# Feed-forward down projection: how the queued down-projection and finishing steps obtain their residual and accumulator tiles across the two token passes

A Trainium2 kernel in Tile, reviewed for correctness before it was run.

## The reference

~~~python
import numpy as np
import jax
import jax.numpy as jnp
def _softmax(x, axis=-1):
    return jax.nn.softmax(x, axis=axis)
def _gelu(x):
    return jax.nn.gelu(x, approximate=True)
def _silu(x):
    return jax.nn.silu(x)
def _sigmoid(x):
    return jax.nn.sigmoid(x)
def _layernorm(x, axis=-1, eps=1e-05):
    m = jnp.mean(x, axis=axis, keepdims=True)
    v = jnp.var(x, axis=axis, keepdims=True)
    return (x - m) / jnp.sqrt(v + eps)
def _scatter_add(tgt, idx, src, axis=0):
    return tgt.at[idx].add(src)
def _segment_sum(src, seg, n):
    return jax.ops.segment_sum(src, seg, n)
kernel_name = 'mk_decoder_preln_d1_seqx_r4_f31d9e'
def setup_inputs(seed: int=0):
    np.random.seed(seed)
    _w = jnp.asarray
    def _rec_inputs():
        import jax
        import jax.numpy as jnp
        _rk = jax.random.key(seed)
        x = -0.0003929 + 0.9999 * jax.random.normal(jax.random.fold_in(_rk, 1), (16, 128, 1024), jnp.float32)
        _lenS = 128 - jax.random.randint(jax.random.fold_in(_rk, 7), (16,), 0, max(1, 128 // 4) + 1, jnp.int32)
        _lenS2 = 128 - jax.random.randint(jax.random.fold_in(_rk, 8), (16,), 0, max(1, 128 // 4) + 1, jnp.int32)
        _ctx_4096P = jax.random.normal(jax.random.fold_in(_rk, 11), (16, 16, 1024), jnp.float32)
        _ctx_4096c = jax.random.dirichlet(jax.random.fold_in(_rk, 511), 0.3 * jnp.ones((16,), jnp.float32), (16, 128))
        _ctx_4096t = jnp.einsum('bsk,bkd->bsd', _ctx_4096c, _ctx_4096P)
        _ctx_4096t = _ctx_4096t * jax.lax.rsqrt(jnp.mean(jnp.square(_ctx_4096t)) + 1e-12) * 0.953939
        ctx_4096 = 2.81802e-05 + 1.00001 * (_ctx_4096t + 0.3 * jax.random.normal(jax.random.fold_in(_rk, 611), (16, 128, 1024), jnp.float32))
        return (x, ctx_4096)
    x, ctx_4096 = _rec_inputs()
    def _L0_attn_setup():
        import jax, jax.numpy as jnp
        import numpy as np
        H = 1024
        D = H // 4
        key = jax.random.key(seed)
        k1, k2, k3, k4, k5 = jax.random.split(key, 5)
        x = jax.random.normal(k1, (4, 1024, H), dtype=jnp.float32)
        s_in = 1.0 / np.sqrt(H)
        Wqkv = jax.random.normal(k2, (H, 3 * D), dtype=jnp.float32) * s_in
        bqkv = jax.random.normal(k3, (3 * D,), dtype=jnp.float32) * 0.01
        Wo = jax.random.normal(k4, (D, H), dtype=jnp.float32) * (1.0 / np.sqrt(D))
        bo = jax.random.normal(k5, (H,), dtype=jnp.float32) * 0.01
        return {'x': x, 'Wqkv': Wqkv, 'bqkv': bqkv, 'Wo': Wo, 'bo': bo}
    _L0_attn_all = _L0_attn_setup()
    _L0_attn_in = {k: v for k, v in _L0_attn_all.items() if k in ('Wqkv', 'bqkv', 'Wo', 'bo')}
    del _L0_attn_all
    def _L0_xattn_setup():
        import jax, jax.numpy as jnp
        import numpy as np
        DIM = 128
        HEADS = 8
        DIM_HEAD = 64
        HIDDEN = HEADS * DIM_HEAD
        SCALE = DIM_HEAD ** (-0.5)
        key = jax.random.key(seed)
        ks = jax.random.split(key, 9)
        b, n = (8, 1024)
        std = 1.0 / np.sqrt(DIM)
        return {'q': jax.random.normal(ks[0], (b, DIM, n), jnp.float32), 'k': jax.random.normal(ks[1], (b, DIM, n), jnp.float32), 'v': jax.random.normal(ks[2], (b, DIM, n), jnp.float32), 'Wq': jax.random.normal(ks[3], (HIDDEN, DIM), jnp.float32) * std, 'Wk': jax.random.normal(ks[4], (HIDDEN, DIM), jnp.float32) * std, 'Wv': jax.random.normal(ks[5], (HIDDEN, DIM), jnp.float32) * std, 'Wo': jax.random.normal(ks[6], (DIM, HIDDEN), jnp.float32) * (1.0 / np.sqrt(HIDDEN)), 'bo': jax.random.normal(ks[7], (DIM,), jnp.float32) * 0.01, 'g': jnp.ones((1, DIM, 1), jnp.float32)}
    _L0_xattn_all = _L0_xattn_setup()
    _L0_xattn_in = {k: v for k, v in _L0_xattn_all.items() if k in ('Wq', 'Wk', 'Wv', 'Wo', 'bo', 'g')}
    del _L0_xattn_all
    def _L0_ffn_setup():
        import jax, jax.numpy as jnp
        import numpy as np
        GROUP = 64
        def dequantize(W_q, scale, zero):
            out, half = W_q.shape
            hi = W_q >> 4 & 15
            lo = W_q & 15
            w = jnp.stack([hi, lo], axis=-1).reshape(out, half * 2).astype(scale.dtype)
            w = w.reshape(out, -1, GROUP)
            w = (w - zero[:, :, None]) * scale[:, :, None]
            return w.reshape(out, half * 2)
        key = jax.random.key(seed)
        ks = jax.random.split(key, 10)
        hidden, inter = (1024, 2752)
        B, S = (4, 256)
        x = jax.random.normal(ks[0], (B, S, hidden), dtype=jnp.float32)
        gate_Wq = jax.random.randint(ks[1], (inter, hidden // 2), 0, 64, dtype=jnp.int32)
        up_Wq = jax.random.randint(ks[2], (inter, hidden // 2), 0, 64, dtype=jnp.int32)
        down_Wq = jax.random.randint(ks[3], (hidden, inter // 2), 0, 64, dtype=jnp.int32)
        gate_scale = jax.random.uniform(ks[4], (inter, hidden // GROUP)) * 0.01 + 0.0001
        gate_zero = jax.random.uniform(ks[5], (inter, hidden // GROUP)) * 15.0
        up_scale = jax.random.uniform(ks[6], (inter, hidden // GROUP)) * 0.01 + 0.0001
        up_zero = jax.random.uniform(ks[7], (inter, hidden // GROUP)) * 15.0
        down_scale = jax.random.uniform(ks[8], (hidden, inter // GROUP)) * 0.01 + 0.0001
        down_zero = jax.random.uniform(ks[9], (hidden, inter // GROUP)) * 15.0
        return {'x': x, 'gate_Wq': gate_Wq, 'up_Wq': up_Wq, 'down_Wq': down_Wq, 'gate_scale': gate_scale, 'gate_zero': gate_zero, 'up_scale': up_scale, 'up_zero': up_zero, 'down_scale': down_scale, 'down_zero': down_zero}
    _L0_ffn_all = _L0_ffn_setup()
    _L0_ffn_in = {k: v for k, v in _L0_ffn_all.items() if k in ('gate_Wq', 'up_Wq', 'down_Wq', 'gate_scale', 'gate_zero', 'up_scale', 'up_zero', 'down_scale', 'down_zero')}
    del _L0_ffn_all
    return {'x': x, 'ctx_4096': ctx_4096, 'L0_attn_Wqkv': _L0_attn_in['Wqkv'], 'L0_attn_bqkv': _L0_attn_in['bqkv'], 'L0_attn_Wo': _L0_attn_in['Wo'], 'L0_attn_bo': _L0_attn_in['bo'], 'L0_xattn_Wq': _L0_xattn_in['Wq'], 'L0_xattn_Wk': _L0_xattn_in['Wk'], 'L0_xattn_Wv': _L0_xattn_in['Wv'], 'L0_xattn_Wo': _L0_xattn_in['Wo'], 'L0_xattn_bo': _L0_xattn_in['bo'], 'L0_xattn_g': _L0_xattn_in['g'], 'L0_ffn_gate_Wq': _L0_ffn_in['gate_Wq'], 'L0_ffn_up_Wq': _L0_ffn_in['up_Wq'], 'L0_ffn_down_Wq': _L0_ffn_in['down_Wq'], 'L0_ffn_gate_scale': _L0_ffn_in['gate_scale'], 'L0_ffn_gate_zero': _L0_ffn_in['gate_zero'], 'L0_ffn_up_scale': _L0_ffn_in['up_scale'], 'L0_ffn_up_zero': _L0_ffn_in['up_zero'], 'L0_ffn_down_scale': _L0_ffn_in['down_scale'], 'L0_ffn_down_zero': _L0_ffn_in['down_zero']}
def reference(x, ctx_4096, L0_attn_Wqkv, L0_attn_bqkv, L0_attn_Wo, L0_attn_bo, L0_xattn_Wq, L0_xattn_Wk, L0_xattn_Wv, L0_xattn_Wo, L0_xattn_bo, L0_xattn_g, L0_ffn_gate_Wq, L0_ffn_up_Wq, L0_ffn_down_Wq, L0_ffn_gate_scale, L0_ffn_gate_zero, L0_ffn_up_scale, L0_ffn_up_zero, L0_ffn_down_scale, L0_ffn_down_zero):
    import jax
    import jax.numpy as jnp
    def _L0_attn_ref(x, Wqkv, bqkv, Wo, bo):
        import jax, jax.numpy as jnp
        import numpy as np
        H = 1024
        D = H // 4
        B, S, C = x.shape
        d = C // 4
        qkv = jnp.einsum('bsc,cf->bsf', x, Wqkv) + bqkv
        qkv = qkv.reshape(B, S, 3, d)
        q, k, v = (qkv[:, :, 0], qkv[:, :, 1], qkv[:, :, 2])
        scale = 1.0 / jnp.sqrt(jnp.float32(d)).astype(x.dtype)
        attn = jnp.einsum('bqd,bkd->bqk', q, k) * scale
        attn = jax.nn.softmax(attn, axis=-1)
        out = jnp.einsum('bqk,bkd->bqd', attn, v)
        return jnp.einsum('bqd,dc->bqc', out, Wo) + bo
    def _L0_xattn_ref(q, k, v, Wq, Wk, Wv, Wo, bo, g):
        import jax, jax.numpy as jnp
        import numpy as np
        DIM = 128
        HEADS = 8
        DIM_HEAD = 64
        HIDDEN = HEADS * DIM_HEAD
        SCALE = DIM_HEAD ** (-0.5)
        b = q.shape[0]
        qh = jnp.einsum('bcn,oc->bon', q, Wq).reshape(b, HEADS, DIM_HEAD, -1)
        kh = jnp.einsum('bcn,oc->bon', k, Wk).reshape(b, HEADS, DIM_HEAD, -1)
        vh = jnp.einsum('bcn,oc->bon', v, Wv).reshape(b, HEADS, DIM_HEAD, -1)
        qh = jax.nn.softmax(qh, axis=-2) * SCALE
        kh = jax.nn.softmax(kh, axis=-1)
        context = jnp.einsum('bhdn,bhen->bhde', kh, vh)
        out = jnp.einsum('bhde,bhdn->bhen', context, qh)
        out = out.reshape(b, HIDDEN, -1)
        out = jnp.einsum('bcn,oc->bon', out, Wo) + bo[None, :, None]
        norm = jnp.maximum(jnp.sqrt(jnp.sum(out * out, axis=1, keepdims=True)), 1e-12)
        return out / norm * g * np.sqrt(DIM)
    def _L0_ffn_ref(x, gate_Wq, up_Wq, down_Wq, gate_scale, gate_zero, up_scale, up_zero, down_scale, down_zero):
        import jax, jax.numpy as jnp
        import numpy as np
        GROUP = 64
        def dequantize(W_q, scale, zero):
            out, half = W_q.shape
            hi = W_q >> 4 & 15
            lo = W_q & 15
            w = jnp.stack([hi, lo], axis=-1).reshape(out, half * 2).astype(scale.dtype)
            w = w.reshape(out, -1, GROUP)
            w = (w - zero[:, :, None]) * scale[:, :, None]
            return w.reshape(out, half * 2)
        Wg = dequantize(gate_Wq, gate_scale, gate_zero)
        Wu = dequantize(up_Wq, up_scale, up_zero)
        Wd = dequantize(down_Wq, down_scale, down_zero)
        g = jnp.einsum('bsh,ih->bsi', x, Wg)
        u = jnp.einsum('bsh,ih->bsi', x, Wu)
        h = jax.nn.silu(g) * u
        return jnp.einsum('bsi,hi->bsh', h, Wd)
    x = x + _L0_attn_ref(_layernorm(x, axis=-1), L0_attn_Wqkv, L0_attn_bqkv, L0_attn_Wo, L0_attn_bo)
    x = x + _L0_xattn_ref(_layernorm(x, axis=-1), ctx_4096, ctx_4096, L0_xattn_Wq, L0_xattn_Wk, L0_xattn_Wv, L0_xattn_Wo, L0_xattn_bo, L0_xattn_g)
    x = x + _L0_ffn_ref(_layernorm(x, axis=-1), L0_ffn_gate_Wq, L0_ffn_up_Wq, L0_ffn_down_Wq, L0_ffn_gate_scale, L0_ffn_gate_zero, L0_ffn_up_scale, L0_ffn_up_zero, L0_ffn_down_scale, L0_ffn_down_zero)
    return x
~~~

## The kernel before

This version read memory that it had not written, or went out of bounds:

~~~text
RuntimeError: Attempt to read data for sbuf tensor R0_10089 (id: 1849) accessed memory that's potentially conflicting with
  - R0_7719 (line 651, id: 1407)
~~~

~~~python
import math
from collections import deque
from contextlib import ExitStack
import concourse.bass as bass
import concourse.tile as tile
from concourse import mybir
from concourse.bass import ds, ts
from concourse.masks import make_identity
from concourse._compat import with_exitstack
F32 = mybir.dt.float32
I32 = mybir.dt.int32
AF = mybir.ActivationFunctionType
ALU = mybir.AluOpType
AX = mybir.AxisListType
PSUM = bass.MemoryType.PSUM
P = 128
B, S, C = 16, 128, 1024
DH = C // 4
HEADS, DIM_HEAD = 8, 64
HIDDEN = HEADS * DIM_HEAD
INTER = 2752
GROUP = 64
EPS = 1e-5
CC = C // P
NB = C // P
TB = 512
BPT = TB // S
NT = B // BPT
JC = C // 2 // P
HB = B // 2
GATE = (1, 5, 6, 7, 2, 3, 4)
DOWN = (1, 2, 6, 5, 3, 7, 4)
BLOCKS = [(b * 2 * P, min(P, (INTER - b * 2 * P) // 2)) for b in range(-(-INTER // (2 * P)))]
@with_exitstack
def decoder_layer(
    ctx: ExitStack,
    tc: tile.TileContext,
    x: bass.AP,
    cx: bass.AP,
    cxt: bass.AP,
    wqkv: bass.AP,
    bqk: bass.AP,
    bv: bass.AP,
    wo: bass.AP,
    bo: bass.AP,
    xwq: bass.AP,
    xwk: bass.AP,
    xwv: bass.AP,
    xwo: bass.AP,
    xbo: bass.AP,
    xg: bass.AP,
    gq: bass.AP,
    gsz: bass.AP,
    uq: bass.AP,
    usz: bass.AP,
    dq: bass.AP,
    dsz: bass.AP,
    out: bass.AP,
):
    nc = tc.nc
    const = ctx.enter_context(tc.tile_pool(name="const", bufs=1))
    xres = ctx.enter_context(tc.tile_pool(name="xres", bufs=1))
    stat = ctx.enter_context(tc.tile_pool(name="stat", bufs=1))
    small = ctx.enter_context(tc.tile_pool(name="small", bufs=4))
    ident = const.tile([P, P], F32, name="ident")
    make_identity(nc, ident)
    eps = const.tile([P, 1], F32, name="eps")
    nc.vector.memset(eps, EPS)
    X = [xres.tile([P, C], F32, name=f"X{b}", tag=f"X{b}") for b in range(HB)]
    late = ExitStack()
    xlate = late.enter_context(tc.tile_pool(name="xlate", bufs=1, side="right"))
    X += [xlate.tile([P, C], F32, name=f"X{b}", tag=f"X{b}") for b in range(HB, B)]
    mv = stat.tile([P, B, 2], F32, name="mv")
    rstd = stat.tile([P, B], F32, name="rstd")
    def row_stats(b):
        st = small.tile([P, 2, 6], F32, name="bnst")
        for h in range(2):
            nc.vector.bn_stats(st[:, h, :], X[b][:, ts(h, 512)])
        nc.vector.bn_aggr(mv[:, b, :], st)
    def row_rstd(b0, n):
        r = rstd[:, ds(b0, n)]
        nc.scalar.activation(r, mv[:, ds(b0, n), 1], AF.Sqrt, bias=eps)
        nc.vector.reciprocal(r, r)
    def normalise(dst, src, b):
        nc.vector.tensor_scalar(
            dst, src, mv[:, b, 0:1], rstd[:, b : b + 1], ALU.subtract, ALU.mult
        )
    pprep = late.enter_context(tc.tile_pool(name="p_w", bufs=8, side="right"))
    praw = late.enter_context(tc.tile_pool(name="p_raw", bufs=2, side="right"))
    psz = late.enter_context(tc.tile_pool(name="p_sz", bufs=1, side="right"))
    dram = ctx.enter_context(tc.tile_pool(name="wdram", bufs=1, space=bass.MemoryType.DRAM))
    wprep = {}
    def load_raw(blk, mat, s):
        start, w = BLOCKS[blk]
        if mat == "d":
            raw = praw.tile([P, 512], I32, name="raw")[:w]
            nc.sync.dma_start(raw, dq[ds(start // 2, w), ts(s, 512)])
            sz = psz.tile([P, 2, 512], F32, name="sz")[:w]
            for g in range(w // 32):
                row = dsz[start // GROUP + g, ts(s, 1024)].rearrange("(t f) -> t f", t=2)
                nc.sync.dma_start(sz[ts(g, 32)], row.partition_broadcast(32))
            return raw, sz[:, 0, :], sz[:, 1, :]
        q, szs = (gq, gsz) if mat == "g" else (uq, usz)
        off = start + s * w
        raw = praw.tile([P, 512], I32, name="raw")[:, : JC * w]
        raw = raw.rearrange("p (j f) -> p j f", j=JC)
        nc.sync.dma_start(raw, q[:, ds(off, w)].rearrange("(jc p) f -> p jc f", p=P))
        sz = psz.tile([P, 2, 512], F32, name="sz").rearrange("p t f -> p (t f)")
        sz = sz[:, : JC * 2 * w].rearrange("p (j f) -> p j f", j=JC)
        for g in range(4):
            rows = szs[:, ds(2 * off, 2 * w)].rearrange("(jc g) f -> g jc f", g=4)
            nc.sync.dma_start(sz[ts(g, 32)], rows[g].partition_broadcast(32))
        return raw, sz[:, :, :w], sz[:, :, w:]
    def prepare():
        for blk, (start, w) in enumerate(BLOCKS):
            for mat in "gud":
                size = [w, 512] if mat == "d" else [P, JC * w]
                def new():
                    return pprep.tile([P, 512], F32, name="pw")[: size[0], : size[1]]
                def shaped(t):
                    return t if mat == "d" else t.rearrange("p (j f) -> p j f", j=JC)
                A = {}
                for s in range(2):
                    raw, scale, zero = load_raw(blk, mat, s)
                    for n, ops in enumerate(
                        (
                            (4, 15, ALU.logical_shift_right, ALU.bitwise_and),
                            (15, None, ALU.bitwise_and),
                        )
                    ):
                        nib = praw.tile([P, 512], I32, name="nib")[: size[0], : size[1]]
                        nib = shaped(nib)
                        nc.vector.tensor_scalar(nib, raw, *ops)
                        a = A[(n, s) if mat == "d" else (s, n)] = new()
                        nc.scalar.copy(shaped(a), nib)
                        nc.gpsimd.tensor_tensor(shaped(a), shaped(a), zero, ALU.subtract)
                        nc.gpsimd.tensor_tensor(shaped(a), shaped(a), scale, ALU.mult)
                    yield
                out = wprep[blk, mat] = dram.tile(
                    [7, *size], F32, name=f"w{mat}{blk}", tag=f"w{mat}{blk}"
                )
                at = {q: i for i, q in enumerate(DOWN if mat == "d" else GATE)}
                def store(q, t):
                    nc.sync.dma_start(out[at[q]], t)
                def comb(a, b, op):
                    t = new()
                    nc.gpsimd.tensor_tensor(t, a, b, op)
                    return t
                store(1, A[0, 0])
                if mat == "d":
                    t1 = comb(A[0, 1], A[0, 0], ALU.subtract)
                    store(5, t1)
                    t2 = comb(A[1, 1], t1, ALU.subtract)
                    store(6, t2)
                    store(7, comb(A[1, 1], A[0, 1], ALU.subtract))
                    store(3, A[1, 1])
                    store(4, comb(A[1, 0], t2, ALU.subtract))
                    store(2, A[1, 0])
                else:
                    s1 = comb(A[1, 0], A[1, 1], ALU.add)
                    store(5, s1)
                    s2 = comb(s1, A[0, 0], ALU.subtract)
                    store(6, s2)
                    store(7, comb(A[0, 0], A[1, 0], ALU.subtract))
                    store(4, A[1, 1])
                    store(3, comb(A[0, 1], s2, ALU.subtract))
                    store(2, A[0, 1])
                yield
    preparing = prepare()
    def prep(n=1):
        for _ in range(n):
            next(preparing, None)
    with (
        tc.tile_pool(name="a_w", bufs=1) as aw,
        tc.tile_pool(name="a_1", bufs=1) as a1,
        tc.tile_pool(name="a_2", bufs=2) as a2,
        tc.tile_pool(name="a_ps", bufs=5, space=PSUM) as aps,
        tc.tile_pool(name="a_tr", bufs=3, space=PSUM) as atr,
    ):
        wqkv_sb = aw.tile([P, CC, 3 * DH], F32, name="wqkv_sb")
        wqkv_v = wqkv.rearrange("(cc p) f -> p cc f", p=P)
        wo_sb = aw.tile([P, DH // P, C], F32, name="wo_sb")
        bqk_sb = aw.tile([P, 4], F32, name="bqk_sb")
        bv_sb = aw.tile([P, DH], F32, name="bv_sb")
        bo_sb = aw.tile([P, C], F32, name="bo_sb")
        for b in range(BPT):
            nc.sync.dma_start(X[b], x[b])
        for c in range(0, CC, 2):
            nc.scalar.dma_start(wqkv_sb[:, c : c + 2, :], wqkv_v[:, c : c + 2, :])
        nc.scalar.dma_start(bqk_sb, bqk)
        nc.scalar.dma_start(bv_sb, bv.partition_broadcast(P).rearrange("p o f -> p (o f)"))
        nc.scalar.dma_start(bo_sb, bo.partition_broadcast(P).rearrange("p o f -> p (o f)"))
        nc.scalar.dma_start(wo_sb, wo.rearrange("(dc p) c -> p dc c", p=P))
        for b in range(BPT, B):
            nc.sync.dma_start(X[b], x[b])
        def project(t):
            bs = range(t * BPT, (t + 1) * BPT)
            for b in bs:
                row_stats(b)
            row_rstd(t * BPT, BPT)
            xnT = a2.tile([P, CC, TB], F32, name="xnT")
            for i, b in enumerate(bs):
                xn = a2.tile([P, C], F32, name="xn")
                normalise(xn, X[b], b)
                prep()
                nc.gpsimd.tensor_tensor(X[b], X[b], bo_sb, ALU.add)
                for h in range(2):
                    tr = atr.tile([P, 4, P], F32, name="tr")
                    for j in range(4):
                        nc.tensor.transpose(tr[:, j, :], xn[:, ts(4 * h + j, P)], ident)
                    dst = xnT[:, ts(h, 4), ts(i, S)]
                    if h == 0:
                        nc.vector.tensor_copy(dst, tr)
                    else:
                        nc.scalar.copy(dst, tr)
            qkT = a2.tile([P, 4, TB], F32, name="qkT")
            for f in range(4):
                ps = aps.tile([P, TB], F32, name="mm")
                for c in range(CC):
                    nc.tensor.matmul(
                        ps,
                        wqkv_sb[:, c, ts(f, P)],
                        xnT[:, c, :],
                        start=(c == 0),
                        stop=(c == CC - 1),
                    )
                nc.scalar.activation(
                    qkT[:, f, :], ps, AF.Identity, bias=bqk_sb[:, f : f + 1]
                )
                prep()
            v = a2.tile([P, BPT, DH], F32, name="v")
            for i in range(BPT):
                ps = aps.tile([P, DH], F32, name="mm")
                for c in range(CC):
                    nc.tensor.matmul(
                        ps,
                        xnT[:, c, ts(i, S)],
                        wqkv_sb[:, c, 2 * DH : 3 * DH],
                        start=(c == 0),
                        stop=(c == CC - 1),
                    )
                nc.vector.tensor_tensor(v[:, i, :], ps, bv_sb, ALU.add)
            return qkT, v
        def weigh(qkT):
            scale = 1.0 / math.sqrt(DH)
            ps = aps.tile([P, BPT, S], F32, name="mm")
            for i in range(BPT):
                for d in range(2):
                    nc.tensor.matmul(
                        ps[:, i, :],
                        qkT[:, d, ts(i, S)],
                        qkT[:, 2 + d, ts(i, S)],
                        start=(d == 0),
                        stop=(d == 1),
                    )
            nmax = small.tile([P, BPT], F32, name="nmax")
            nc.vector.tensor_reduce(nmax, ps, AX.X, ALU.max, negate=True)
            nc.vector.tensor_scalar(nmax, nmax, scale, None, ALU.mult)
            at = a1.tile([P, BPT, S], F32, name="at")
            den = small.tile([P, BPT], F32, name="den")
            for i in range(BPT):
                nc.scalar.activation(
                    at[:, i, :],
                    ps[:, i, :],
                    AF.Exp,
                    bias=nmax[:, i : i + 1],
                    scale=scale,
                    accum_out=den[:, i : i + 1],
                )
            nc.vector.reciprocal(den, den)
            nc.vector.tensor_tensor(
                at, at, den.unsqueeze(2).to_broadcast([P, BPT, S]), ALU.mult
            )
            return at
        def attend(t, at, v):
            tr = atr.tile([P, BPT, S], F32, name="tr")
            for i in range(BPT):
                nc.tensor.transpose(tr[:, i, :], at[:, i, :], ident)
            atT = a1.tile([P, BPT, S], F32, name="atT")
            nc.vector.tensor_copy(atT, tr)
            oT = a1.tile([P, 2, TB], F32, name="oT")
            for d in range(2):
                ps = aps.tile([P, BPT, S], F32, name="mm")
                for i in range(BPT):
                    nc.tensor.matmul(
                        ps[:, i, :], v[:, i, ts(d, P)], atT[:, i, :], start=True, stop=True
                    )
                nc.scalar.copy(oT[:, d, :], ps.rearrange("p i s -> p (i s)"))
            for i in range(BPT):
                b = t * BPT + i
                for h in range(2):
                    ps = aps.tile([P, 512], F32, name="mm")
                    for d in range(2):
                        nc.tensor.matmul(
                            ps,
                            oT[:, d, ts(i, S)],
                            wo_sb[:, d, ts(h, 512)],
                            start=(d == 0),
                            stop=(d == 1),
                        )
                    nc.vector.tensor_tensor(X[b][:, ts(h, 512)], ps, X[b][:, ts(h, 512)], ALU.add)
        qkv = project(0)
        for t in range(NT):
            qkT, v = qkv
            at = weigh(qkT)
            if t + 1 < NT:
                qkv = project(t + 1)
            attend(t, at, v)
            for b in range(t * BPT, (t + 1) * BPT):
                row_stats(b)
    row_rstd(0, B)
    with (
        tc.tile_pool(name="b_w", bufs=1) as bw,
        tc.tile_pool(name="b_1", bufs=1) as b1,
        tc.tile_pool(name="b_2", bufs=2) as b2,
        tc.tile_pool(name="b_3", bufs=3) as b3,
        tc.tile_pool(name="b_ps", bufs=4, space=PSUM) as bps,
        tc.tile_pool(name="b_k", bufs=1, space=PSUM) as bpk,
        tc.tile_pool(name="b_tr", bufs=2, space=PSUM) as btr,
    ):
        wq_sb = bw.tile([P, HIDDEN], F32, name="wq_sb")
        wk_sb = bw.tile([P, HIDDEN], F32, name="wk_sb")
        wv_sb = bw.tile([P, 4, S], F32, name="wv_sb")
        xwo_sb = bw.tile([P, 4, S], F32, name="xwo_sb")
        g_sb = bw.tile([P, HEADS, S], F32, name="g_sb")
        xbo_sb = bw.tile([P, 1], F32, name="xbo_sb")
        gs_sb = bw.tile([P, 1], F32, name="gs_sb")
        ones = bw.tile([P, P], F32, name="ones")
        nc.sync.dma_start(wk_sb, xwk)
        nc.sync.dma_start(wq_sb, xwq)
        nc.sync.dma_start(wv_sb, xwv.rearrange("(r p) s -> p r s", p=P))
        nc.sync.dma_start(xwo_sb, xwo.rearrange("(r p) o -> p r o", p=P))
        nc.sync.dma_start(xbo_sb, xbo)
        nc.sync.dma_start(gs_sb, xg)
        nc.vector.tensor_scalar(gs_sb, gs_sb, math.sqrt(S), None, ALU.mult)
        nc.vector.memset(ones, 1.0)
        tc.keep_in_program_order(nc.scalar.preload_act_table_set("natural_log_exp_and_others"))
        def mix_weights():
            D = DIM_HEAD
            for e in range(2):
                ps = bps.tile([P, 4, S], F32, name="mm")
                for r in range(4):
                    nc.tensor.matmul(
                        ps[:, r, :],
                        wv_sb[ts(e, D), r, :],
                        xwo_sb[ts(e, D), r, :],
                        start=True,
                        stop=True,
                    )
                dst = g_sb.rearrange("p (r e) o -> p e r o", e=2)[:, e]
                nc.scalar.mul(dst, ps, D**-0.5)
        pend = deque()
        def later(units, fn):
            pend.append([units, fn])
        def tick():
            for p in pend:
                p[0] -= 1
            due = [p for p in pend if p[0] <= 0]
            for p in due:
                pend.remove(p)
            for p in due:
                p[1]()
        def load_ctx(b):
            c = b2.tile([P, C], F32, name="cx")
            nc.scalar.dma_start(c, cx[b])
            ct = b2.tile([P, NB, S], F32, name="cxt")
            nc.scalar.dma_start(ct, cxt[b])
            return c, ct
        def key_unit(c_sb, oc, khT, ksum):
            ps = bpk.tile([P, 2, 512], F32, name="kps")
            for h in range(2):
                nc.tensor.matmul(
                    ps[:, h, :], wk_sb[:, ts(oc, P)], c_sb[:, ts(h, 512)], start=True, stop=True
                )
            nmax = small.tile([P, 1], F32, name="knmax")
            nc.vector.tensor_reduce(nmax, ps, AX.XY, ALU.max, negate=True)
            ke = b2.tile([P, 2, 512], F32, name="ke")
            nc.scalar.activation(ke, ps, AF.Exp, bias=nmax, accum_out=ksum[:, oc : oc + 1])
            def turn():
                kf = ke.rearrange("p h n -> p (h n)")
                for h in range(2):
                    tr = btr.tile([P, 4, P], F32, name="tr")
                    for j in range(4):
                        nc.tensor.transpose(tr[:, j, :], kf[:, ts(4 * h + j, P)], ident)
                    nc.scalar.copy(khT[:, ts(h, 4), ts(oc, P)], tr)
            later(2, turn)
        def query_unit(xn, nb, qs):
            ps = bps.tile([P, HEADS, DIM_HEAD], F32, name="mm")
            nc.tensor.matmul(
                ps.rearrange("p h d -> p (h d)"), xn[:, ts(nb, P)], wq_sb, start=True, stop=True
            )
            wide = [P, HEADS, DIM_HEAD]
            mx = small.tile([P, HEADS], F32, name="qmx")
            nc.vector.tensor_reduce(mx, ps, AX.X, ALU.max)
            qe = b3.tile(wide, F32, name="qe")
            nc.vector.tensor_tensor(qe, ps, mx.unsqueeze(2).to_broadcast(wide), ALU.subtract)
            nc.scalar.activation(qe, qe, AF.Exp)
            den = small.tile([P, HEADS], F32, name="qden")
            nc.vector.tensor_reduce(den, qe, AX.X, ALU.add)
            nc.vector.reciprocal(den, den)
            nc.gpsimd.tensor_tensor(qe, qe, den.unsqueeze(2).to_broadcast(wide), ALU.mult)
            def turn():
                qf = qe.rearrange("p h d -> p (h d)")
                tr = btr.tile([P, 4, P], F32, name="tr")
                for r in range(4):
                    nc.tensor.transpose(tr[:, r, :], qf[:, ts(r, P)], ident)
                nc.scalar.copy(qs[:, :, ts(nb, P)], tr)
            later(3, turn)
        def context(ct, khT, ksum, m_sb):
            ps = bps.tile([P, HIDDEN], F32, name="mm")
            for nb in range(NB):
                nc.tensor.matmul(
                    ps, ct[:, nb, :], khT[:, nb, :], start=(nb == 0), stop=(nb == NB - 1)
                )
            kc = b1.tile([P, HIDDEN], F32, name="kc")
            nc.scalar.copy(kc, ps)
            krec = small.tile([P, 4], F32, name="krec")
            nc.vector.reciprocal(krec, ksum)
            def mix():
                D = DIM_HEAD
                for q in range(2):
                    mp = bps.tile([P, 2, 2, S], F32, name="mm")
                    for i in range(2):
                        r = 2 * q + i
                        nc.tensor.matmul(
                            mp[:, i].rearrange("p e o -> p (e o)"),
                            kc[:, ts(r, P)],
                            g_sb[:, ts(r, 2), :].rearrange("p e o -> p (e o)"),
                            start=True,
                            stop=True,
                        )
                    for e in range(2):
                        half = ts(e, D)
                        nc.vector.tensor_tensor(
                            m_sb[half, ts(q, 2), :],
                            mp[half, :, e, :],
                            krec[half, ts(q, 2)].unsqueeze(2).to_broadcast([D, 2, S]),
                            ALU.mult,
                        )
            later(1, mix)
        def project_out(b, qs, m_sb):
            y = b1.tile([P, C], F32, name="y")
            sq = b1.tile([P, C], F32, name="sq")
            for h in range(2):
                ps = bps.tile([P, 512], F32, name="mm")
                for r in range(4):
                    nc.tensor.matmul(
                        ps, m_sb[:, r, :], qs[:, r, ts(h, 512)], start=(r == 0), stop=(r == 3)
                    )
                nc.scalar.activation(y[:, ts(h, 512)], ps, AF.Identity, bias=xbo_sb)
                nc.scalar.activation(sq[:, ts(h, 512)], ps, AF.Square, bias=xbo_sb)
            def norms():
                for h in range(2):
                    ps = bps.tile([P, 512], F32, name="mm")
                    nc.tensor.matmul(ps, ones, sq[:, ts(h, 512)], start=True, stop=True)
                    nc.scalar.activation(sq[:, ts(h, 512)], ps, AF.Ln)
                nc.scalar.activation(sq, sq, AF.Exp, scale=-0.5)
                nc.vector.scalar_tensor_tensor(y, sq, 1e12, y, ALU.min, ALU.mult)
                nc.vector.scalar_tensor_tensor(X[b], y, gs_sb, X[b], ALU.mult, ALU.add)
                row_stats(b)
            later(2, norms)
        ctxs = [load_ctx(0), load_ctx(1)]
        mix_weights()
        for b in range(B):
            xn = b2.tile([P, C], F32, name="xn2")
            normalise(xn, X[b], b)
            khT = b1.tile([P, NB, HIDDEN], F32, name="khT")
            qs = b2.tile([P, 4, C], F32, name="qs")
            ksum = b2.tile([P, 4], F32, name="ksum")
            m_sb = b2.tile([P, 4, S], F32, name="m_sb")
            for oc in range(4):
                key_unit(ctxs[b][0], oc, khT, ksum)
                tick()
                query_unit(xn, 2 * oc, qs)
                tick()
                query_unit(xn, 2 * oc + 1, qs)
                tick()
                prep()
            later(3, lambda a=(ctxs[b][1], khT, ksum, m_sb): context(*a))
            later(7, lambda a=(b, qs, m_sb): project_out(*a))
            if b + 2 < B:
                ctxs.append(load_ctx(b + 2))
        while pend:
            tick()
    for _ in preparing:
        pass
    row_rstd(0, B)
    xt_late = dram.tile([2, 2, P, JC, TB], F32, name="xt_late", tag="xt_late")
    x_late = dram.tile([HB, P, C], F32, name="x_late", tag="x_late")
    def turned(b, pool, psum, put):
        for n in range(2):
            xn = pool.tile([P, C // 2], F32, name="xn3", tag="h")
            normalise(xn, X[b].rearrange("p (j n) -> p n j", n=2)[:, n, :], b)
            tr = psum.tile([P, JC, P], F32, name="tr", tag="o")
            for j in range(JC):
                nc.tensor.transpose(tr[:, j, :], xn[:, ts(j, P)], ident)
            put(n, tr)
    with (
        tc.tile_pool(name="d_x", bufs=4) as dx,
        tc.tile_pool(name="d_ps", bufs=4, space=PSUM) as dps,
    ):
        for b in range(HB, B):
            nc.sync.dma_start(x_late[b - HB], X[b])
            half, i = divmod(b - HB, BPT)
            def keep(n, tr):
                t = dx.tile([P, JC, S], F32, name="xt")
                if n == 0:
                    nc.vector.tensor_copy(t, tr)
                else:
                    nc.scalar.copy(t, tr)
                nc.sync.dma_start(xt_late[n, half][:, :, ts(i, S)], t)
            turned(b, dx, dps, keep)
    late.close()
    with (
        tc.tile_pool(name="c_x", bufs=1, reuse_waits="tile") as cxp,
        tc.tile_pool(name="c_w", bufs=10, reuse_waits="tile") as cw,
        tc.tile_pool(name="c_wd", bufs=5, reuse_waits="tile") as cwd,
        tc.tile_pool(name="c_h", bufs=14, reuse_waits="tile") as ch,
        tc.tile_pool(name="c_t", bufs=5, reuse_waits="tile") as ct,
        tc.tile_pool(name="c_gu", bufs=4, space=PSUM) as cgu,
        tc.tile_pool(name="c_o", bufs=4, space=PSUM) as cop,
    ):
        steps = deque()
        def down_steps(n):
            for _ in range(min(n, len(steps))):
                steps.popleft()()
        def token_operands(ps):
            T = {
                q: cxp.tile([P, JC, TB], F32, name=f"T{q}", tag=f"T{q}") for q in range(1, 8)
            }
            b12 = cxp.tile([P, JC, TB], F32, name="b12", tag="b12")
            blocks = {(0, 0): T[1], (1, 0): T[2], (0, 1): b12, (1, 1): T[3]}
            if ps == 0:
                for b in range(HB):
                    half, i = divmod(b, BPT)
                    def keep(n, tr):
                        dst = blocks[n, half][:, :, ts(i, S)]
                        if n == 0:
                            nc.vector.tensor_copy(dst, tr)
                        else:
                            nc.scalar.copy(dst, tr)
                    turned(b, ch, cop, keep)
            else:
                for k in ((0, 0), (0, 1), (1, 1), (1, 0)):
                    nc.sync.dma_start(blocks[k], xt_late[k])
            nc.vector.tensor_tensor(T[5], b12, T[1], ALU.subtract)
            nc.vector.tensor_tensor(T[6], T[3], T[5], ALU.subtract)
            nc.vector.tensor_tensor(T[7], T[3], b12, ALU.subtract)
            nc.vector.tensor_tensor(T[4], T[2], T[6], ALU.subtract)
            return T
        def products(blk, mat, T, got):
            w = BLOCKS[blk][1]
            bank = {}
            def temp(name):
                return ct.tile([P, TB], F32, name=name, tag=name, bufs=2)[:w]
            for i, q in enumerate(GATE):
                wt = cw.tile([P, 512], F32, name="w")[:, : JC * w]
                nc.sync.dma_start(wt, wprep[blk, mat][i])
                wt = wt.rearrange("p (j f) -> p j f", j=JC)
                first = {2: 1, 3: 5, 4: 7}.get(q, q)
                if first == q:
                    bank[q] = cgu.tile([P, TB], F32, name=f"p{q}", tag="gu")[:w]
                ps = bank[first]
                for j in range(JC):
                    nc.tensor.matmul(
                        ps,
                        wt[:, j, :],
                        T[q][:, j, :],
                        start=(first == q and j == 0),
                        stop=(q in (2, 6, 3, 4) and j == JC - 1),
                        skip_group_check=True,
                    )
                if q == 1:
                    p1 = temp("p1")
                    nc.scalar.copy(p1, ps)
                elif q == 6:
                    u2 = temp("u2")
                    nc.vector.tensor_tensor(u2, ps, p1, ALU.add)
                    v = temp("v")
                    nc.vector.tensor_tensor(v, bank[5], u2, ALU.add)
                elif q == 7:
                    got((1, 1), ps, v)
                elif q == 2:
                    got((0, 0), ps, None)
                elif q == 3:
                    got((0, 1), ps, u2)
                elif q == 4:
                    got((1, 0), ps, u2)
                down_steps(2)
        def down(blk, hs, ps):
            w = BLOCKS[blk][1]
            def comb(a, b, op):
                t = ch.tile([P, TB], F32, name="hs", tag="h")[:w]
                nc.gpsimd.tensor_tensor(t, a, b, op)
                return t
            L = {1: hs[0, 0], 2: hs[1, 0], 4: hs[1, 1]}
            L[7] = comb(hs[0, 0], hs[0, 1], ALU.subtract)
            L[5] = comb(hs[0, 1], hs[1, 1], ALU.add)
            L[6] = comb(L[5], hs[0, 0], ALU.subtract)
            L[3] = comb(hs[1, 0], L[6], ALU.subtract)
            bank, wts = {}, {}
            def step(k, q, i):
                if i == 0:
                    wts[q] = cwd.tile([P, 512], F32, name="wd")[:w]
                    nc.sync.dma_start(wts[q], wprep[blk, "d"][k])
                first = {2: 1, 3: 5, 4: 7}.get(q, q)
                if first == q:
                    bank[q, i] = cop.tile([P, 512], F32, name="po", tag="o")
                po = bank[first, i]
                nc.tensor.matmul(
                    po,
                    L[q][:, ts(i, S)],
                    wts[q],
                    start=(first == q),
                    stop=(q in (2, 6, 3, 4)),
                    skip_group_check=True,
                )
                c0, c1 = ts(0, 512), ts(1, 512)
                acc = {
                    1: R2[i],
                    2: X[i][:, c0],
                    6: R2[i],
                    5: X[BPT + i][:, c1],
                    3: X[i][:, c1],
                    7: X[BPT + i][:, c1],
                    4: X[BPT + i][:, c0],
                }[q]
                if q == 1 and blk == 0:
                    nc.vector.tensor_copy(acc, po)
                else:
                    nc.vector.tensor_tensor(acc, po, acc, ALU.add)
            for k, q in enumerate(DOWN):
                for i in range(BPT):
                    steps.append(lambda a=(k, q, i): step(*a))
            if blk < len(BLOCKS) - 1:
                return
            def finish(i):
                for b, c in ((i, 1), (BPT + i, 0), (BPT + i, 1)):
                    xb = X[b][:, ts(c, 512)]
                    nc.vector.tensor_tensor(xb, xb, R2[i], ALU.add)
                for b in (i, BPT + i):
                    (nc.gpsimd if ps == 0 else nc.sync).dma_start(out[ps * HB + b], X[b])
            for i in range(BPT):
                steps.append(lambda i=i: finish(i))
        for ps in range(2):
            T = token_operands(ps)
            if ps == 1:
                X = [xres.tile([P, C], F32, name=f"X{b}", tag=f"X{b}") for b in range(HB)]
                for b in range(HB):
                    nc.gpsimd.dma_start(X[b], x_late[b])
            R2 = [cxp.tile([P, 512], F32, name=f"R{i}", tag=f"R{i}") for i in range(BPT)]
            for blk, (start, w) in enumerate(BLOCKS):
                sg, hs = {}, {}
                def gate(k, bank, add):
                    t = sg[k] = ct.tile([P, TB], F32, name="sg")[:w]
                    if add is None:
                        nc.scalar.activation(t, bank, AF.Silu)
                    else:
                        nc.vector.tensor_tensor(t, bank, add, ALU.add)
                        nc.scalar.activation(t, t, AF.Silu)
                def up(k, bank, add):
                    t = hs[k] = ch.tile([P, TB], F32, name="h", tag="h")[:w]
                    if add is None:
                        nc.vector.tensor_tensor(t, bank, sg[k], ALU.mult)
                    else:
                        nc.vector.tensor_tensor(t, bank, add, ALU.add)
                        nc.gpsimd.tensor_tensor(t, t, sg[k], ALU.mult)
                products(blk, "g", T, gate)
                products(blk, "u", T, up)
                down(blk, hs, ps)
            if ps == 1:
                down_steps(len(steps))
def kernel(**inputs):
    import numpy as np
    import concourse.bacc as bacc
    from concourse.bass_utils import run_bass_kernel_spmd
    a = {k: np.asarray(v) for k, v in inputs.items()}
    order = np.concatenate(
        [start + s + 2 * np.arange(w) for start, w in BLOCKS for s in range(2)]
    )
    subs = [(start + s * w, w) for start, w in BLOCKS for s in range(2)]
    def scale_zero(scale, zero):
        sc, ze = scale[order].T, zero[order].T
        return np.concatenate([m[:, o : o + w] for o, w in subs for m in (sc, ze)], axis=1)
    n_down = INTER // GROUP
    down_sz = np.stack(
        [a["L0_ffn_down_scale"].T.reshape(n_down, 2, 512), a["L0_ffn_down_zero"].T.reshape(n_down, 2, 512)],
        axis=2,
    ).reshape(n_down, 2 * C)
    bqkv = a["L0_attn_bqkv"]
    data = {
        "x": a["x"],
        "cx": a["ctx_4096"],
        "cxt": a["ctx_4096"].transpose(0, 2, 1).reshape(B, NB, P, S).transpose(0, 2, 1, 3),
        "wqkv": a["L0_attn_Wqkv"],
        "bqk": bqkv[: 2 * DH].reshape(4, P).T,
        "bv": bqkv[2 * DH :].reshape(1, DH),
        "wo": a["L0_attn_Wo"],
        "bo": a["L0_attn_bo"].reshape(1, C),
        "xwq": a["L0_xattn_Wq"].T,
        "xwk": a["L0_xattn_Wk"].T,
        "xwv": a["L0_xattn_Wv"],
        "xwo": a["L0_xattn_Wo"].T,
        "xbo": a["L0_xattn_bo"].reshape(S, 1),
        "xg": a["L0_xattn_g"].reshape(S, 1),
        "gq": a["L0_ffn_gate_Wq"][order].T,
        "gsz": scale_zero(a["L0_ffn_gate_scale"], a["L0_ffn_gate_zero"]),
        "uq": a["L0_ffn_up_Wq"][order].T,
        "usz": scale_zero(a["L0_ffn_up_scale"], a["L0_ffn_up_zero"]),
        "dq": a["L0_ffn_down_Wq"].T,
        "dsz": down_sz,
    }
    nc = bacc.Bacc("TRN2", target_bir_lowering=False, num_devices=1)
    arrays, args = {}, []
    for name, v in data.items():
        v = np.ascontiguousarray(v)
        arrays[f"in_{name}"] = v
        args.append(
            nc.dram_tensor(f"in_{name}", v.shape, mybir.dt.from_np(v.dtype), kind="ExternalInput").ap()
        )
    res = nc.dram_tensor("out_0", (B, S, C), F32, kind="ExternalOutput").ap()
    with tile.TileContext(nc) as tc:
        decoder_layer(tc, *args, res)
    r = run_bass_kernel_spmd(nc, [arrays], core_ids=[0])
    return r.results[0]["out_0"]
~~~

## The change

The down projection of each block is queued as small steps that run during the next block's gate and up products, so pass 0's last block is drained inside pass 1. By then `X` and `R2` name the second pass's tiles. The change passes both lists into `down` as `xs` and `r2`, so each queued step keeps the tiles of the pass that queued it. Pass 0's residuals should then be finished and stored while pass 1 is already multiplying.

~~~diff
--- before.py
+++ after.py
@@ -586,9 +586,9 @@
                     got((0, 1), ps, u2)
                 elif q == 4:
                     got((1, 0), ps, u2)
                 down_steps(2)
-        def down(blk, hs, ps):
+        def down(blk, hs, ps, xs, r2):
             w = BLOCKS[blk][1]
             def comb(a, b, op):
                 t = ch.tile([P, TB], F32, name="hs", tag="h")[:w]
                 nc.gpsimd.tensor_tensor(t, a, b, op)
@@ -616,15 +616,15 @@
                     skip_group_check=True,
                 )
                 c0, c1 = ts(0, 512), ts(1, 512)
                 acc = {
-                    1: R2[i],
-                    2: X[i][:, c0],
-                    6: R2[i],
-                    5: X[BPT + i][:, c1],
-                    3: X[i][:, c1],
-                    7: X[BPT + i][:, c1],
-                    4: X[BPT + i][:, c0],
+                    1: r2[i],
+                    2: xs[i][:, c0],
+                    6: r2[i],
+                    5: xs[BPT + i][:, c1],
+                    3: xs[i][:, c1],
+                    7: xs[BPT + i][:, c1],
+                    4: xs[BPT + i][:, c0],
                 }[q]
                 if q == 1 and blk == 0:
                     nc.vector.tensor_copy(acc, po)
                 else:
@@ -635,12 +635,12 @@
             if blk < len(BLOCKS) - 1:
                 return
             def finish(i):
                 for b, c in ((i, 1), (BPT + i, 0), (BPT + i, 1)):
-                    xb = X[b][:, ts(c, 512)]
-                    nc.vector.tensor_tensor(xb, xb, R2[i], ALU.add)
+                    xb = xs[b][:, ts(c, 512)]
+                    nc.vector.tensor_tensor(xb, xb, r2[i], ALU.add)
                 for b in (i, BPT + i):
-                    (nc.gpsimd if ps == 0 else nc.sync).dma_start(out[ps * HB + b], X[b])
+                    (nc.gpsimd if ps == 0 else nc.sync).dma_start(out[ps * HB + b], xs[b])
             for i in range(BPT):
                 steps.append(lambda i=i: finish(i))
         for ps in range(2):
             T = token_operands(ps)
@@ -666,9 +666,9 @@
                         nc.vector.tensor_tensor(t, bank, add, ALU.add)
                         nc.gpsimd.tensor_tensor(t, t, sg[k], ALU.mult)
                 products(blk, "g", T, gate)
                 products(blk, "u", T, up)
-                down(blk, hs, ps)
+                down(blk, hs, ps, X, R2)
             if ps == 1:
                 down_steps(len(steps))
 def kernel(**inputs):
     import numpy as np
~~~

## The check

The check is the build for the chip, then a run in the instruction-level simulator with its race detector on. The run must end, and the outputs must be finite and agree with the reference within bounds. The ways it can end:

A. it passes
B. a data race: two accesses to the same memory (SBUF, PSUM or DRAM) that nothing orders, a PSUM bank conflict among them
C. a semaphore race: a wait that different increments can meet, or an increment or clear that is not ordered with a wait and can change what the wait sees
D. deadlock or hang: instructions wait on each other for ever, whether the build finds the cycle, the simulator stops, or the run times out
E. NaN or inf turns up in an output or on the way
F. wrong values: finite, but they differ from the reference by more than the check allows
G. a read of memory that was never written or still holds another tile's data, or an access out of bounds
H. the build refuses the kernel: no space, an operand or instruction that the hardware rules do not allow, or a check of the builder such as low-precision accumulation
I. the chip stops the program with an error

## The review, before the run

**Binding.** `step` and `finish` now close over `xs`, `r2`, `ps`, `blk`, `w`, `L`, `bank` and `wts`, all locals of one `down` call. The lambdas bind `k, q, i` by default arguments. `down(blk, hs, ps, X, R2)` evaluates the lists while they still belong to the current pass. No late-bound name remains in the queued code.

**Queue count.** A block queues 7 × 4 = 28 steps, and its 14 products pop 2 each, so 28 are popped. Pass 0's block 10 queues 28 + 4 `finish` = 32. Pass 1's block 0 pops the 28 matmul steps. Block 1 pops the 4 finishes first, then 24 of block 0's steps. The lag stays at 4, and 36 steps are left for `down_steps(len(steps))`. Every step runs once.

**R2.** The old `R{i}` is last read in pass 0's `finish`. The new one is first written by `nc.vector.tensor_copy(acc, po)` in pass 1's block 0, which is traced after the four finishes. That write covers all 512 columns. The earlier failure, an accumulate into a new R tile that nothing had written, cannot recur.

**X, the least trusted place.** `nc.gpsimd.dma_start(X[b], x_late[b])` is traced before the leftover steps that still read and write the old `X{b}`, and the tag has one slot. The new tile gets its slot at this DMA, and the old tile's release depends on all its accessors, later-traced ones included. So the load must wait for the `finish` stores, which are on the same issuing engine and later in the code.

A cycle would need `finish` to depend on the new X. It needs only the old X, the old R2, pass 0's `L`, the `wd` loads and `o` banks, and both of those tags are claimed by the leftovers before pass 1's steps. The first reader of the new X is pass 1 block 0, `q == 2`, which follows all finishes. The Pool queue would deadlock only if the scheduler held strict code order around a slot-blocked DMA. Other ready work may pass it, so the stores and combinations can go first.

**Slots.** `h` has 14 slots. Eight are live for the block being drained and four are being produced, so 12; with the 4-step lag only `L[4]` survives into the next block's combinations. `o` has four banks and each group of four is evacuated before the next. `gu` (4) plus `o` (4) is 8 banks. The sizes are unchanged from the version that built.

**PSUM accumulation.** Each bank holds one group, started once by `first == q`. The later `q` of the pair (2, 3, 4) adds with start false after the mid-group read, and tile dependencies order that pair.

**Algebra.** Gate and up follow Winograd's seven products with P4's sign folded into `T[4] = T[2] - T[6]`. Down folds the same sign into `comb(A[1, 0], t2, ALU.subtract)`. `R2` collects P1 + P6 and `finish` adds it to the three quadrants that need it. Even and odd channels match `order`, the nibbles and the packed down rows.

**Last block.** w = 96: `L`, `wts`, the gate and up banks and scale rows (three groups of 32) are all cut to 96. Every read stays inside what was written.

**Pass 1 inputs.** `xt_late[k]` is indexed (n, half), as `keep` wrote it. `x_late` holds the residual before the feed-forward. All `T` tiles are wholly rewritten, and their old readers are traced earlier. The output index `ps * HB + b` is bound per pass.

**Attention phases.** Layer norm, softmax axes, head mixing and the norm over the output channel agree with the reference. The arithmetic is fp32 with one Winograd level, so rounding should be small.

Chances: A 76%, B 4%, C 1%, D 8%, E 1%, F 4%, G 4%, H 1%, I 1%.

Forecast: A.

## The result

The version passed the check. It also gave the right result on a Trainium2 chip.

## Why

The two versions differ only in how `down` reaches its residual and accumulator tiles, so the earlier error decides the main point. That error names `R0_10089` against `R0_7719` and gives line 651. Counted from the diff's hunk headers, line 651 is the `R2 = [cxp.tile(...)` list.

**Accumulator R2.** After pass 0 the queue holds block 10's 28 matmul steps and 4 `finish` calls. Pass 1 rebinds `R2` before it pops any of them. In the earlier version the first leftover step (q = 1, blk 10) looked up `R2[i]` late and took the branch `nc.vector.tensor_tensor(acc, po, acc, ALU.add)`. That reads a new tile that nothing had written, in bytes that still belonged to the old tile.

With `down(blk, hs, ps, X, R2)` the step holds pass 0's list. The new R tile is first touched by pass 1 block 0's `nc.vector.tensor_copy(acc, po)`. Each block of pass 1 pops 14 × 2 = 28 steps, so that copy is popped in block 1, after the four finishes. The old tile's last reader therefore comes before the new tile's first writer in code order too.

**Residual X.** The rebinding also had to cover `X`. Had only `r2` been passed (not run), the leftover steps would have accumulated into the tiles just loaded from `x_late`. `finish` would then have stored those under `out[ps * HB + b]` with ps = 0. All that memory is written, so nothing would have refused the read; the outputs would simply have been wrong.

**Reuse of the X slots.** The waiter comes first in code order: `nc.gpsimd.dma_start(X[b], x_late[b])`. The holders come later: the leftover steps, and the `finish` stores of the old `X{b}`, also issued from `nc.gpsimd` in pass 0. The tag has one slot, so the load waits for the later-traced stores.

This is no cycle. The leftovers need the old X, the old R2, pass 0's `L`, the `wd` tiles and the `o` banks, and none of these waits for the new X. The new X is first read by the q = 2 steps of pass 1 block 0, popped after the finishes.

It also needs ready Pool work to be scheduled ahead of the blocked load. The build, the simulator run and the chip run all ended, so that held. The schedule itself is not shown.

**Store against reload.** Two DMAs touch the same X bytes. The old tile's release depends on all its accessors, the store included. The race detector was on and raised nothing.

**PSUM partial reads.** The bank of q = 1 is read, then q = 2 adds to it with start false. The Trainium skill's page "PSUM — Partial Sum Buffer" allows a synchronised read in the middle of a group and says vector and scalar accesses leave the written-bits alone. Each of these banks holds one group at a time, so no other group's start can clear its bits.

**Sums.** `R2` gathers products 1 and 6, and `finish` adds it to the three quadrants that need it. Agreement with the reference confirms the signs for this input.

The evidence does not say how close the outputs came to the bounds, nor how much margin the 14 `h` slots leave.

## On a chip

The Trainium skill's page "ScalarE: Activation LUTs" reports measured `exp` off by up to 165 ULP, and this kernel uses Exp, Ln, Sqrt and Silu. Here a chip run also gave the right result, for this input only.

## The review in hindsight

The review was right. The deciding step was the queue count: 28 + 4 calls left after pass 0, 28 popped in pass 1's block 0, and the four finishes popped first in block 1. That puts the old `R{i}`'s last reader before `nc.vector.tensor_copy(acc, po)` and shows that the new X is not read until the old one is finished.

It also named the right doubtful place, the `X{b}` reload traced ahead of the old tile's remaining readers, and looked for a cycle instead of stopping at the unusual order. That part rests on a scheduling rule, "Other ready work may pass it", not on a line of code; the build and both runs bore it out.

The `h` count of eight tiles for the block being drained is slightly cautious, since `hs[0, 1]` feeds only two combinations and no matmul. The conclusion does not depend on it.

## What to carry to other kernels

When work is queued as closures and drained after a loop variable or tile list is rebound, check every free name in the closure, not only the one that an error message names. A late-bound accumulator was refused here as a read of bytes that conflicted with an earlier tile; a late-bound tile that had already been loaded would have given no such warning. When a new tile's first write is traced before the old tile's last readers, list what those readers need and confirm that none of it waits for the new tile.
